# A change to a kernel

A Trainium2 kernel in Tile for eight cores. Each change is traced through the code before it is run; then its result is given, and at the end why.

## The inputs

From the reference program:

~~~python
kernel_name = 'mk_seq_postln_d1_jaxref_r8_ef3ef9'
_drawn_inputs = setup_float32
def setup_float32(seed: int=0):
    np.random.seed(seed)
    _w = jnp.asarray
    def _L0_attn_setup():
        import jax, jax.numpy as jnp
        import numpy as np
        HIDDEN = 512
        NHQ = 32
        NHKV = 8
        HEAD_DIM = HIDDEN // NHQ
        THETA = 10000.0
        def _rope(x, theta_base):
            b, h, s, d = x.shape
            inv_freq = 1.0 / theta_base ** (jnp.arange(0, d, 2, dtype=jnp.float32)[:d // 2] / d)
            freqs = jnp.arange(s, dtype=jnp.float32)[:, None] * inv_freq[None, :]
            cos = jnp.cos(freqs).astype(x.dtype)
            sin = jnp.sin(freqs).astype(x.dtype)
            x1, x2 = (x[..., :d // 2], x[..., d // 2:])
            return jnp.concatenate([x1 * cos - x2 * sin, x2 * cos + x1 * sin], axis=-1)
        key = jax.random.key(0)
        ks = jax.random.split(key, 5)
        std = 1.0 / np.sqrt(HIDDEN)
        x = jax.random.normal(ks[0], (2, 256, HIDDEN), dtype=jnp.float32)
        Wq = jax.random.normal(ks[1], (HIDDEN, HIDDEN), dtype=jnp.float32) * std
        Wk = jax.random.normal(ks[2], (HIDDEN, NHKV * HEAD_DIM), dtype=jnp.float32) * std
        Wv = jax.random.normal(ks[3], (HIDDEN, NHKV * HEAD_DIM), dtype=jnp.float32) * std
        Wo = jax.random.normal(ks[4], (HIDDEN, HIDDEN), dtype=jnp.float32) * std
        return {'x': x, 'Wq': Wq, 'Wk': Wk, 'Wv': Wv, 'Wo': Wo}
    _L0_attn_in = _L0_attn_setup()
    def _L0_ffn_setup():
        import jax, jax.numpy as jnp
        import numpy as np
        TOP_K = 2
        key = jax.random.key(0)
        k0, k1, k2 = jax.random.split(key, 3)
        B, S, D, H, E = (4, 256, 512, 512, 8)
        sc = 1.0 / np.sqrt(D).astype(np.float32)
        x = jax.random.normal(k0, (B, S, D), dtype=jnp.float32)
        W_gate = jax.random.normal(k1, (D, E), dtype=jnp.float32) * sc
        b_gate = jnp.zeros((E,), dtype=jnp.float32)
        W_e = jax.random.normal(k2, (E, D, H), dtype=jnp.float32) * sc
        b_e = jnp.zeros((E, H), dtype=jnp.float32)
        return {'x': x, 'W_gate': W_gate, 'b_gate': b_gate, 'W_e': W_e, 'b_e': b_e}
    _L0_ffn_in = _L0_ffn_setup()
    _d = {'L0_attn_x': _L0_attn_in['x'], 'L0_attn_Wq': _L0_attn_in['Wq'], 'L0_attn_Wk': _L0_attn_in['Wk'], 'L0_attn_Wv': _L0_attn_in['Wv'], 'L0_attn_Wo': _L0_attn_in['Wo'], 'L0_ffn_W_gate': _L0_ffn_in['W_gate'], 'L0_ffn_b_gate': _L0_ffn_in['b_gate'], 'L0_ffn_W_e': _L0_ffn_in['W_e'], 'L0_ffn_b_e': _L0_ffn_in['b_e']}
    _x0 = _d['L0_attn_x']
    _d['L0_attn_x'] = jax.random.normal(jax.random.fold_in(jax.random.key(0), 1), (2, 1024, 512), dtype=_x0.dtype)
    del _x0
    return _d
def setup_float32(seed=0):
    import zlib
    import numpy as np
    out = dict(_drawn_inputs(seed))
    spreads = {'L0_ffn_b_gate': (0.0, 0.1), 'L0_ffn_b_e': (0.0, 0.1)}
    factors = {}
    for name, (base, spread) in spreads.items():
        noise = np.random.default_rng([zlib.crc32(name.encode()), seed]).standard_normal(out[name].shape)
        drawn = base * np.exp(spread * noise) if base else spread * noise
        out[name] = jnp.asarray(drawn.astype(out[name].dtype))
    for name, factor in factors.items():
        out[name] = (out[name] * factor).astype(out[name].dtype)
    return out
def setup_inputs():
    return {k: jnp.asarray(v).astype(jnp.bfloat16) for k, v in setup_float32(0).items()}
~~~

## The kernel

This version passes the check below.

~~~python
from contextlib import ExitStack
import ml_dtypes
import numpy as np
import concourse.bass as bass
from concourse import mybir
from concourse.libnrt import PhysicalAddress, get_dma_mask_from_physical, logical_to_physical_core_id
BF = mybir.dt.bfloat16
F32 = mybir.dt.float32
F16 = mybir.dt.float16
ALU = mybir.AluOpType
ACTF = mybir.ActivationFunctionType
ENG = mybir.EngineType
AX = mybir.AxisListType
S, D, NH, NKV, HD, E = 1024, 512, 32, 8, 16, 8
P = 128
def input_shard_spec():
    return {"L0_attn_x": ("core_a", None, None)}
def _tables():
    inv = 1.0 / 10000.0 ** (np.arange(0, HD, 2, dtype=np.float32) / HD)
    fr = np.arange(S, dtype=np.float32)[:, None] * inv[None, :]
    cos, sin = np.cos(fr), np.sin(fr)
    cosf = np.concatenate([cos, cos], 1)
    sinf = np.concatenate([-sin, sin], 1)
    c = np.arange(256)
    kt = np.zeros((5, P, 256), np.float32)
    for i in range(5):
        tok = 4 * c + i if i < 4 else 4 * (32 * (c // 128) + c % 32) + c % 128 // 32
        for j in range(4):
            kt[i, 32 * j:32 * j + 16] = cosf[tok].T
            kt[i, 32 * j + 16:32 * j + 32] = sinf[tok].T
    qt = np.zeros((4, P, 2, 32), np.float32)
    for i in range(4):
        t = 4 * (128 * np.arange(2)[None, :] + np.arange(128)[:, None]) + i
        qt[i, :, :, :16] = cosf[t]
        qt[i, :, :, 16:] = sinf[t]
    m, j, r, g = np.ogrid[:64, :2, :4, :32]
    tm = np.stack([np.where(4 * (32 * j + g) + r <= 4 * m + i, 0.0, -1e30).reshape(64, 256) for i in range(4)])
    mk = np.zeros((4, P, 32), np.float32)
    for i in range(4):
        for r in range(4):
            for g in range(32):
                mk[i, 32 * r + g] = (4 * g + r <= 4 * np.arange(32) + i)
    return kt, qt.reshape(4, P, 64), mk, tm
def kernel(tc, ins, outs):
    nc = tc.nc
    x, out = ins["L0_attn_x"], outs[0]
    Wq, Wk, Wv, Wo = (ins["L0_attn_" + n] for n in ("Wq", "Wk", "Wv", "Wo"))
    Wg, bg, We, be = (ins["L0_ffn_" + n] for n in ("W_gate", "b_gate", "W_e", "b_e"))
    kt_np, qt_np, mk_np, tm_np = _tables()
    bfnp = ml_dtypes.bfloat16
    tab_d = nc.inline_tensor(np.concatenate([
        kt_np[:4].astype(np.float16).view(np.uint16), np.broadcast_to(kt_np[4:].astype(np.float16).view(np.uint16), (4, P, 256)),
        mk_np.astype(bfnp).view(np.uint16), qt_np.astype(np.float32).view(np.uint16)], 2), name="tables")
    tmask_d = nc.inline_tensor(tm_np.astype(bfnp), name="tmaskd")
    pid = nc.partition_id()
    ii = pid & 3
    b4 = pid & 4
    with ExitStack() as st:
        cst = st.enter_context(tc.sbuf_pool(name="cst", bufs=1))
        wk2 = st.enter_context(tc.sbuf_pool(name="wk2", bufs=2))
        ppool = st.enter_context(tc.sbuf_pool(name="pp", bufs=6))
        rpool = st.enter_context(tc.sbuf_pool(name="rp", bufs=6))
        psO = st.enter_context(tc.psum_pool(name="psO", bufs=1))
        psM = st.enter_context(tc.psum_pool(name="psM", bufs=3))
        st_ps = st.enter_context(ExitStack())
        pz = {"z": None, "s": st_ps.enter_context(tc.psum_pool(name="psS", bufs=2))}
        idf = cst.tile([P, P + 64], BF, name="ident_sb")
        ident = idf[:, 0:P]
        fold = idf[:, P:P + 64]
        x_sb = cst.tile([64, 4, D], BF, name="x_sb")
        Wk_sb = cst.tile([P, 4, 128], BF, name="Wk_sb")
        Wv_sb = cst.tile([P, 4, 128], BF, name="Wv_sb")
        Wq_sb = cst.tile([P, 4, D], BF, name="Wq_sb")
        tab = cst.tile([P, 672], mybir.dt.uint16, name="tab_sb")
        ktab = tab[:, 0:512].bitcast(F16).rearrange("p (t n) -> p t n", t=2)
        mask = tab[:, 512:544].bitcast(BF)
        qtab = tab[:, 544:672].bitcast(F32).rearrange("p (t n) -> p t n", t=2)
        xo = cst.tile([P, 2, D], BF, name="xo")
        ones = cst.tile([P, P], BF, name="ones")
        Wo_sb = cst.tile([P, 4, D], BF, name="Wo_sb")
        Wg_sb = cst.tile([P, 4, E], BF, name="Wg_sb")
        We_sb = cst.tile([P, E, 4, D], BF, name="We_sb")
        bgb = cst.tile([P, E], BF, name="bgb")
        bE = cst.tile([P, D], BF, name="bE")
        wTs = [cst.tile([P, 64], BF, name=f"wT{i}") for i in range(2)]
        avg = cst.tile([P, P], F32, name="avg")
        nb2 = cst.tile([P, 4, D], BF, name="nb2")
        warm = cst.tile([P, 512], BF, name="warm")
        scr = cst.tile([P, 1], F32, name="scr")
        mhalf = cst.tile([P, 1], F32, name="mhalf")
        half = cst.tile([P, 1], F32, name="half")
        epsc = cst.tile([P, 1], F32, name="epsc")
        nc.vector.memset(warm[:], 0.0)
        nc.vector.memset(mhalf[:], -0.5)
        xon = x.rearrange("o (t p r) d -> t p (o r) d", t=2, p=P, r=4)
        Wqv = Wq.rearrange("(p k) n -> p k n", p=P)
        def load(eng, *which):
            for w in which:
                eng.dma_start(out=dmas[w][0], in_=dmas[w][1])
        dmas = dict(
            x=(x_sb[:].rearrange("p r d -> p (r d)"), x.rearrange("o (p r) d -> p (o r) d", r=4)[0:64]),
            Wk=(Wk_sb[:], Wk.rearrange("(p k) n -> p k n", p=P)),
            xo0=(xo[:, 0:1], xon[0][:, bass.ds(ii, 1), :]), xo1=(xo[:, 1:2], xon[1][:, bass.ds(ii, 1), :]),
            Wq0=(Wq_sb[:, :, 0:256], Wqv[:, :, 0:256]), Wq1=(Wq_sb[:, :, 256:512], Wqv[:, :, 256:512]),
            tab=(tab[:], tab_d[bass.ds(ii, 1), :, :].rearrange("o p n -> (o p) n")),
            Wv=(Wv_sb[:], Wv.rearrange("(p k) n -> p k n", p=P)), Wo=(Wo_sb[:], Wo.rearrange("(k p) n -> p k n", p=P)),
            Wg=(Wg_sb[:], Wg.rearrange("(p k) n -> p k n", p=P)), be=(bE[0:E], be[:, :]),
            bg=(bgb[:], bg.rearrange("(o e) -> o e", o=1).to_broadcast([P, E])))
        for h in range(2):
            dmas[f"nb{h}"] = (nb2[64 * h:64 * h + 64], be.rearrange("(q h) n -> h q n", h=2)[h:h + 1].to_broadcast([64, 4, D]))
        for e in range(E):
            dmas[f"We{e}"] = (We_sb[:, e], We[e].rearrange("(p k) n -> p k n", p=P))
        def warmup(n, wps=None):
            if wps is None:
                wps = psM.tile([P, 512], F32, name="wps", tag="m")[:]
            for i in range(n):
                nc.tensor.matmul(wps, lhsT=warm[:, 0:P], rhs=warm[:, 0:wps.free_size()], start=True, stop=True)
        Vaug = cst.tile([P, 8, 8, 32], BF, name="Vaug")
        WkE = cst.tile([P, 4, 8, 2, HD], BF, name="WkE")
        xT = cst.tile([P, 4, 2, P], BF, name="xT")
        xq = [cst.tile([P, 4, P], BF, name=f"xq{t}") for t in range(2)]
        KT0 = cst.tile([P, 2, 2, P], BF, name="KT0")
        kvm = [cst.tile([P, 3, 64 + 64 * i], BF, name=f"kvm{i}") for i in range(2)]
        kve = [cst.tile([P, 8, 3, 64 + 64 * i], BF, name=f"kve{i}") for i in range(2)]
        sel = [cst.tile([P, 3, 2 + 2 * i, P], BF, name=f"sel{i}") for i in range(2)]
        QT = [cst.tile([P, 2, 4, P], BF, name=f"QT{t}") for t in range(2)]
        WoC = cst.tile([P, 4, D], BF, name="WoC")
        mxd = cst.tile([P, 4, 64], BF, name="mxd")
        O_tok = [cst.tile([P, D], BF, name=f"O_tok{s}") for s in range(4)]
        wmean = cst.tile([P, 4], F32, name="wmean")
        pinv = cst.tile([P, 1], BF, name="pinv")
        ninv = cst.tile([P, 1], BF, name="ninv")
        xhl = cst.tile([P, 4], F32, name="xhl")
        wtree = cst.tile([P, 2, 512], F32, name="wtree")
        junk = cst.tile([P, D], BF, name="junk")
        land = [cst.tile([64, 8, 2 if i == 0 else 1, D], BF, name=f"land{i}") for i in range(3)]
        groups = [list(range(8))]
        mine = cst.tile([1, 1], F32, name="mine")
        every = cst.tile([1, 8, 1], F32, name="every")
        good = cst.tile([1, 1], mybir.dt.int32, name="good")
        rcpA = cst.tile([64, 8, 16], F32, name="rcpA")
        nmask = cst.tile([P, 32], F32, name="nmask")
        tmask = cst.tile([64, 256], BF, name="tmask")
        shared = [l[:] for l in land]
        st_cc = st.enter_context(ExitStack())
        cc = st_cc.enter_context(tc.collective(replica_groups=groups, shared_outs=shared + [every[:]] + [k[:] for k in kve], sems=6))
        def key_rows(j, hf, hs):
            if j < 2:
                return KT0[hs, hf, j]
            return sel[0][hs, hf, j - 2] if j < 4 else sel[1][hs, hf, j - 4]
        def x_tr(r, act):
            ps = psM.tile([P, 4, 2, 64], BF, name="xps", tag="m")
            for k in range(4):
                for u in range(2):
                    nc.tensor.transpose(ps[:, k, u], x_sb[:, r + u, k::4], ident[0:64, 0:64])
            o = xT[:].rearrange("p k b (r g) -> p k r b g", r=4)
            eng = nc.scalar.copy if act else nc.vector.tensor_copy
            for u in range(2):
                eng(out=o[:, :, r + u], in_=ps[:, :, u].rearrange("p k (b g) -> p k b g", b=2))
        def xq_tr(t, act):
            ps = psM.tile([P, 4, P], BF, name="xqps", tag="m")
            for k in range(4):
                nc.tensor.transpose(ps[:, k], xo[:, t, k::4], ident)
            (nc.scalar.copy if act else nc.vector.tensor_copy)(out=xq[t][:], in_=ps[:])
        qps, qds = {}, {}
        def q_proj(t, f):
            qps[t, f] = psM.tile([P, 256], F32, name="qp", tag="m")
            for k in range(4):
                nc.tensor.matmul(qps[t, f][:], lhsT=xq[t][:, k], rhs=Wq_sb[:, k, 256 * f:256 * f + 256], start=k == 0, stop=k == 3)
        def q_rope(t, f, between=None):
            qa = wk2.tile([P, 16, HD], F32, name="qa")
            qb = wk2.tile([P, 16, HD], F32, name="qb")
            qd = qds[t, f] = wk2.tile([P, 4, 4, 2, HD], BF, name="qd")
            qpv = qps[t, f][:].rearrange("p (h d) -> p h d", h=16)
            cosb = qtab[:, t, 0:16].unsqueeze(1).to_broadcast([P, 16, HD])
            s0 = qtab[:, t, 16:24].unsqueeze(1).to_broadcast([P, 16, 8])
            s1 = qtab[:, t, 24:32].unsqueeze(1).to_broadcast([P, 16, 8])
            nc.vector.tensor_tensor(out=qa[:], in0=qpv, in1=cosb, op=ALU.mult)
            nc.vector.tensor_tensor(out=qb[:, :, 0:8], in0=qpv[:, :, 8:16], in1=s0, op=ALU.mult)
            nc.vector.tensor_tensor(out=qb[:, :, 8:16], in0=qpv[:, :, 0:8], in1=s1, op=ALU.mult)
            if between:
                between()
            nc.vector.tensor_tensor(out=qd[:, :, :, 0, :].rearrange("p q j d -> p j q d"),
                                    in0=qa[:].rearrange("p (j q) d -> p j q d", j=4),
                                    in1=qb[:].rearrange("p (j q) d -> p j q d", j=4), op=ALU.add)
            qdf = qd[:].rearrange("p q j c d -> p (q j) c d")
            nc.vector.tensor_copy(out=qdf[:, :, 1, :], in_=qdf[:, :, 0, :])
        def q_tr(t, f, act):
            qtp = psM.tile([P, 4, P], BF, name="qtp", tag="m")
            qdv = qds[t, f][:].rearrange("p q j c d -> p q (j c d)")
            for q in range(4):
                nc.tensor.transpose(qtp[:, q], qdv[:, q], ident)
            (nc.scalar.copy if act else nc.vector.tensor_copy)(out=QT[t][:, f], in_=qtp[:])
        kps = {}
        def k_proj(hf):
            kp = kps[hf] = psM.tile([P, 256], F32, name="kp", tag="m")
            for k in range(4):
                nc.tensor.matmul(kp[:], lhsT=WkE[:, k, 4 * hf:4 * hf + 4].rearrange("p g c d -> p (g c d)"),
                                 rhs=xT[:, k].rearrange("p b q -> p (b q)"), start=k == 0, stop=k == 3)
        def k_fin(hf):
            nc.vector.tensor_tensor(out=KT0[:, hf].rearrange("p b q -> p (b q)"), in0=kps[hf][:], in1=ktab[:, 1], op=ALU.mult)
        def v_proj(act):
            vp = psM.tile([P, 2, 128], F32, name="vp", tag="m")
            for jb in range(2):
                for k in range(4):
                    nc.tensor.matmul(vp[:, jb], lhsT=xT[:, k, jb], rhs=Wv_sb[:, k], start=k == 0, stop=k == 3)
            (nc.scalar.copy if act else nc.vector.tensor_copy)(out=Vaug[:, 0:2, :, 0:16].rearrange("p j g d -> p (j g) d"),
                                                               in_=vp[:].rearrange("p j (g d) -> p (j g) d", g=8))
        def kv_own(t):
            n = 64 + 64 * t
            kp = psM.tile([P, 3, n], F32, name="kvp", tag="m")
            for c in range(3):
                for k in range(4):
                    w = WkE[:, k, 4 * c:4 * c + 4].rearrange("p g c d -> p (g c d)") if c < 2 else Wv_sb[:, k]
                    nc.tensor.matmul(kp[:, c], lhsT=w, rhs=xq[t][:, k, P - n:P], start=k == 0, stop=k == 3)
            tab = ktab[:, 0, 64 + 64 * t:128 + 128 * t].unsqueeze(1).to_broadcast([P, 2, n])
            nc.vector.tensor_tensor(out=kvm[t][:, 0:2], in0=kp[:, 0:2], in1=tab, op=ALU.mult)
            nc.vector.tensor_copy(out=kvm[t][:, 2], in_=kp[:, 2])
            cc.remote_dma_broadcast_einops(kve[t][:], kvm[t][:], remote_sem=cc.sems[4 + t], repeat="R p c f -> S p R c f")
        def kv_take(t):
            cc.wait_inc(cc.sems[4 + t], 16, acquire=[kve[t][:]])
            src = kve[t][:, bass.ds(b4, 4)].rearrange("p r c (b g) -> p (c b) r g", g=32)
            nc.vector.tensor_copy(out=sel[t][:].rearrange("p c b (r g) -> p (c b) r g", r=4), in_=src)
        def v_tr(t, act):
            n = 2 + 2 * t
            ps = psM.tile([P, n, P], BF, name="vtp", tag="m")
            for b in range(n):
                nc.tensor.transpose(ps[:, b], sel[t][:, 2, b], ident)
            (nc.scalar.copy if act else nc.vector.tensor_copy)(out=Vaug[:, n:2 * n, :, 0:16].rearrange("p j g d -> p (j g) d"),
                                                               in_=ps[:].rearrange("p j (g d) -> p (j g) d", g=8))
        def wo_mean_act(k):
            nc.scalar.activation(out=junk[:], in_=Wo_sb[:, k], func=ACTF.Copy, scale=-1.0 / D, accum_out=wmean[:, k:k + 1])
        wsrc = [Wo_sb[:, 2:4]]
        def wo_mean(part):
            for i in range(1) if part == 0 else range(1, 9):
                n = 256 >> i
                nxt = wtree[:, :, 512 - 2 * n:512 - n]
                nc.gpsimd.tensor_tensor(out=nxt, in0=wsrc[0][:, :, 0:n], in1=wsrc[0][:, :, n:2 * n], op=ALU.add)
                wsrc[0] = nxt
            if part:
                nc.gpsimd.tensor_scalar(out=wmean[:, 2:4], in0=wsrc[0].rearrange("p k o -> p (k o)"), scalar1=-1.0 / D, scalar2=0.0, op0=ALU.mult, op1=ALU.add)
        def wo_center(k):
            for c in (k, k + 1):
                nc.gpsimd.tensor_scalar(out=WoC[:, c], in0=Wo_sb[:, c], scalar1=wmean[:, c:c + 1], scalar2=1.0, op0=ALU.add, op1=ALU.mult)
        def x_mean():
            mp = psM.tile([P, 4], F32, name="mp", tag="m")
            for s in range(4):
                for h in range(2):
                    for k in range(4):
                        nc.tensor.matmul(mp[64 * h:64 * h + 64, s:s + 1], lhsT=xq[s // 2][:, k, 64 * (s % 2):64 * (s % 2) + 64], rhs=ninv[:],
                                         start=k == 0, stop=k == 3)
            hi = wk2.tile([P, 4], BF, name="xhi")
            nc.vector.tensor_copy(out=hi[:], in_=mp[:])
            nc.vector.tensor_copy(out=xhl[0:64], in_=hi[0:64])
            nc.vector.tensor_tensor(out=xhl[64:128], in0=mp[64:128], in1=hi[64:128], op=ALU.subtract)
            nc.gpsimd.tensor_tensor(out=mxd[:], in0=fold.unsqueeze(1).to_broadcast([P, 4, 64]),
                                    in1=xhl[:].unsqueeze(2).to_broadcast([P, 4, 64]), op=ALU.mult)
        pts, OTt = {}, {}
        def diag_mask(eng, pt):
            pm = pt[:, :, :, 0:128].rearrange("p u q (b n) -> p (u q) b n", b=2)[:, :, :, 0:32]
            eng.tensor_tensor(out=pm, in0=pm, in1=mask.unsqueeze(1).unsqueeze(1).to_broadcast([P, 8, 2, 32]), op=ALU.mult)
        def scores(g, on_dve=False):
            s, hf, pr = g
            t, h = divmod(s, 2)
            q0 = 64 * h
            dgl = pr == s
            nB = 32 if dgl else 64
            w = 64 + nB
            sps = []
            for jp in range(2):
                sp = pz["s"].tile([P, 2, 512], F32, name="sp", tag="s")
                spv = sp[:, :, 0:4 * w].rearrange("p u (q n) -> p u q n", q=4)
                sps.append(spv)
                for b in range(2):
                    j = 2 * pr + b
                    o0, n = (0, 64) if b == 0 else (64, nB)
                    for u in range(2):
                        jj = 2 * jp + u
                        nc.tensor.matmul(spv[:, u, :, o0:o0 + n], lhsT=key_rows(j, hf, slice(32 * jj, 32 * jj + 32)),
                                         rhs=QT[t][32 * jj:32 * jj + 32, hf, :, q0 + 64 - n:q0 + 64], start=True, stop=True)
            pts[g] = []
            for jp in range(2):
                pt = ppool.tile([P, 2, 4, 128], BF, name="pt")
                nc.scalar.activation(out=pt[:, :, :, 0:w], in_=sps[jp], func=ACTF.Exp, scale=0.25)
                if dgl and not on_dve and jp == 0:
                    diag_mask(nc.gpsimd, pt)
                pts[g].append(pt)
        def pv(g):
            s, hf, pr = g
            nB = 32 if pr == s else 64
            if hf == 0 and pr == 0:
                OTt[s] = psO.tile([P, 2, 4, 64], F32, name="OTs")
            OT = OTt[s][:, hf]
            for b in range(2):
                j = 2 * pr + b
                o0, n = (0, 64) if b == 0 else (64, nB)
                for jj in range(4):
                    nc.tensor.matmul(OT[32 * jj:32 * jj + 32, :, 64 - n:64], lhsT=Vaug[:, j, 4 * hf + jj, :],
                                     rhs=pts[g][jj // 2][:, jj % 2, :, o0:o0 + n], start=j == 0, stop=j == 2 * s + 1)
        def o_fin(s, hf, act):
            ots = wk2.tile([P, 4, 64], BF, name="ots")
            (nc.scalar.copy if act else nc.vector.tensor_copy)(out=ots[:], in_=OTt[s][:, hf])
            def rest():
                otp = psM.tile([64, 4, 4, 32], BF, name="otp", tag="m")
                for q in range(4):
                    for c in (0, 32):
                        nc.tensor.transpose(otp[c:c + 32, q].rearrange("p j c -> p (j c)"), ots[:, q, c:c + 32], ident)
                rcp = rcpA[:, 2 * s + hf].rearrange("p (q j o) -> p q j o", q=4, o=1)
                nc.vector.reciprocal(out=rcp, in_=otp[:, :, :, 16:17])
                ov = O_tok[s][0:64].rearrange("p (f j q d) -> p f q j d", f=2, j=4, q=4)
                nc.vector.tensor_tensor(out=ov[:, hf], in0=otp[:, :, :, 0:16], in1=rcp.to_broadcast([64, 4, 4, 16]), op=ALU.mult)
            return rest
        def ffn(blk, tail, sums=False):
            segs = (blk,)
            W = 64
            nz = E // 2
            outs_ = [slice(0, 64), slice(64, P)]
            quad = [slice(c, c + 32) for c in range(0, P, 32)]
            y2 = land[0][:, 0, blk] if blk < 2 else land[blk - 1][:, 0, 0]
            v = {}
            def a(hs=(0, 1)):
                if hs[0] == 0:
                    v["OTn"] = wk2.tile([P, 4, W], BF, name="OTn")
                k0, n = 2 * hs[0], 2 * len(hs)
                o2 = psM.tile([P, n, W], F32, name="o2", tag="m")
                for k in range(n):
                    nc.tensor.matmul(o2[:, k], lhsT=O_tok[blk][:, 128 * (k0 + k):128 * (k0 + k) + 128], rhs=ident[:, 0:64], start=True, stop=True)
                (nc.scalar.copy if tail else nc.vector.tensor_copy)(out=v["OTn"][:, k0:k0 + n], in_=o2[:])
            def b0():
                sT = v["sT"] = psM.tile([P, 4, W], F32, name="sT", tag="m")
                own = slice(64 * (blk % 2), 64 * (blk % 2) + 64)
                nc.tensor.matmul(sT[:], lhsT=ones[:], rhs=mxd[:, blk].unsqueeze(1).to_broadcast([P, 4, 64]), start=True, stop=False)
                for k in range(4):
                    nc.tensor.matmul(sT[:, k], lhsT=xo[:, blk // 2, k::4], rhs=ident[:, own], start=False, stop=False)
                b_wo(0)
            def b_wo(hf):
                for k in range(4):
                    for c in (2 * hf, 2 * hf + 1):
                        nc.tensor.matmul(v["sT"][:, k], lhsT=WoC[:, c, k::4], rhs=v["OTn"][:, c], start=False, stop=k == 3 and c == 3)
            def b1():
                b_wo(1)
                sT = v["sT"]
                xh = v["xh"] = wk2.tile([P, 2, 4, W], BF, name="xh")
                v["sq"] = wk2.tile([P, 4, W], BF, name="sq")
                if tail:
                    for k in (0, 2):
                        nc.vector.tensor_copy(out=xh[:, 0, k:k + 2], in_=sT[:, k:k + 2])
                    nc.scalar.activation(out=v["sq"][:], in_=xh[:, 0], func=ACTF.Square)
                else:
                    nc.vector.tensor_copy(out=xh[:, 0], in_=sT[:])
                    nc.gpsimd.tensor_tensor(out=v["sq"][:], in0=xh[:, 0], in1=xh[:, 0], op=ALU.mult)
                nc.vector.tensor_tensor(out=xh[:, 1], in0=sT[:], in1=xh[:, 0], op=ALU.subtract)
            def b():
                b0()
                b1()
            def gate():
                lp = v["lp"] = psM.tile([P, E + 1], F32, name="lp", tag="m")
                for k in range(4):
                    for c, hs in enumerate(quad):
                        nc.tensor.matmul(lp[hs, E:E + 1], lhsT=v["sq"][:, k, 32 * (c % 2):32 * (c % 2) + 32], rhs=pinv[:], start=k == 0, stop=False)
                for a_ in range(2):
                    for k in range(4):
                        for c, hs in enumerate(quad):
                            nc.tensor.matmul(lp[hs, 0:E], lhsT=v["xh"][:, a_, k, 32 * (c % 2):32 * (c % 2) + 32], rhs=Wg_sb[:, k], start=False, stop=a_ == 1 and k == 3)
                sd = v["sd"] = wk2.tile([P, 1], F32, name="sd")
                if tail:
                    nc.scalar.activation(out=sd[:], in_=lp[:, E:E + 1], func=ACTF.Sqrt, bias=epsc[:])
                else:
                    ve = wk2.tile([P, 1], F32, name="ve")
                    nc.vector.tensor_scalar(out=ve[:], in0=lp[:, E:E + 1], scalar1=1e-5, scalar2=None, op0=ALU.add)
                    nc.gpsimd.tensor_tensor(out=sd[:], in0=ve[:], in1=half[:], op=ALU.pow)
            def lg():
                lg = v["lg"] = wk2.tile([P, E], F32, name="lg")
                nc.vector.scalar_tensor_tensor(out=lg[:], in0=bgb[:], scalar=v["sd"][:], in1=v["lp"][:, 0:E], op0=ALU.mult, op1=ALU.add)
            def top2(*beside):
                beside = list(beside) + [lambda: None] * 3
                lg = v["lg"]
                m8 = wk2.tile([P, 8], F32, name="m8")
                nc.vector.max(out=m8[:], in_=lg[:])
                beside[0]()
                nc.vector.memset(m8[:, 2:8], 3.0e38)
                beside[1]()
                lr = wk2.tile([P, E], F32, name="lr")
                nc.vector.match_replace(out=lr[:], in_to_replace=m8[:], in_values=lg[:], imm_value=-3.0e38)
                beside[2]()
                w = wk2.tile([P, E], F32, name="w")
                nc.vector.tensor_tensor(out=w[:], in0=lg[:], in1=lr[:], op=ALU.not_equal)
                v["wb"] = wk2.tile([P, E], BF, name="wb")
                nc.vector.tensor_scalar(out=v["wb"][:], in0=w[:], scalar1=v["sd"][:], scalar2=0.5, op0=ALU.mult, op1=ALU.mult)
                dg = v["dg"] = wk2.tile([P, nz, W], BF, name="dg")
                for h, hs in enumerate(outs_):
                    nc.gpsimd.tensor_tensor(out=dg[hs], in0=hfold[hs].unsqueeze(1).to_broadcast([64, 4, 64]),
                                            in1=w[hs, h::2].unsqueeze(2).to_broadcast([64, 4, 64]), op=ALU.mult)
            def z(p, ks=(0, 1, 2, 3)):
                if ks[0] == 0:
                    v["z", p] = (pz["z"].tile([P, D], F32, name="zz", tag="z") if tail or blk == 2 and p == 3 and pz["z"] else psM.tile([P, D], F32, name="zp", tag="m"))[:]
                zp = v["z", p]
                for k in ks:
                    for c, hs in enumerate(quad):
                        nc.tensor.matmul(zp[hs], lhsT=v["xh"][:, 0, k, 32 * (c % 2):32 * (c % 2) + 32], rhs=We_sb[:, 2 * p + c // 2, k], start=k == 0, stop=k == 3)
            def nbs():
                v["nbs"] = wk2.tile([P, D], BF, name="nbs")
                nc.gpsimd.tensor_scalar(out=v["nbs"][:], in0=nb2[:, 2], scalar1=v["sd"][:], scalar2=1.0, op0=ALU.mult, op1=ALU.mult)
            def zc(p):
                v["zc", p] = wk2.tile([P, D], BF, name="zc")
                nc.scalar.copy(out=v["zc", p][:], in_=v["z", p])
            def r(p):
                v["r", p] = rpool.tile([P, D], BF, name="r")
                if ("zc", p) in v:
                    nc.vector.tensor_tensor(out=v["r", p][:], in0=v["zc", p][:], in1=v["nbs"][:], op=ALU.max)
                    return
                nc.vector.scalar_tensor_tensor(out=v["r", p][:], in0=nb2[:, p], scalar=v["sd"][:], in1=v["z", p],
                                               op0=ALU.mult, op1=ALU.max)
            def y(p):
                for h in range(2):
                    for c in (0, 32):
                        nc.tensor.matmul(v["yh"][h][c:c + 32], lhsT=v["dg"][:, p, c:c + 32], rhs=v["r", p][:, 256 * h:256 * h + 256], start=False, stop=p == nz - 1)
            def wbias():
                wtp = psM.tile([E, W], F32, name="wtp", tag="m")
                nc.tensor.matmul(wtp[:], lhsT=v["wb"][:], rhs=hfold[:], start=True, stop=True)
                wT = v["wT"] = wTs[blk % 2]
                (nc.scalar.copy if tail else nc.vector.tensor_copy)(out=wT[0:E], in_=wtp[:])
            def y0i():
                if tail:
                    v["yh"] = [psM.tile([W, 256], F32, name="yph", tag="m")[:] for _ in range(2)]
                else:
                    v["yp"] = psM.tile([P, 256], F32, name="yp", tag="m")
                    v["yh"] = [v["yp"][hs] for hs in outs_]
                for k in range(4):
                    for h in range(2):
                        for c in (0, 32):
                            nc.tensor.matmul(v["yh"][h][c:c + 32, k::4], lhsT=v["xh"][:, 0, k, c:c + 32], rhs=ident[:, 64 * h:64 * h + 64], start=k == 0, stop=False)
            def y0b():
                for h in range(2):
                    for c in (0, 32):
                        nc.tensor.matmul(v["yh"][h][c:c + 32], lhsT=v["wT"][:, c:c + 32], rhs=bE[:, 256 * h:256 * h + 256], start=False, stop=False)
            def y0():
                y0i()
                y0b()
            def fin():
                rs = v["rs"] = wk2.tile([P, 1], F32, name="rs")
                if not tail:
                    ysb = v["ysb"] = wk2.tile([P, 256], F32, name="ysb")
                    if sums:
                        v["st"] = wk2.tile([P, 2], F32, name="st")
                        sqj = wk2.tile([P, 256], BF, name="sqj")
                        nc.scalar.activation(out=ysb[:], in_=v["yp"][:], func=ACTF.Copy, accum_out=v["st"][:, 0:1])
                        nc.scalar.activation(out=sqj[:], in_=ysb[:], func=ACTF.Square, accum_out=v["st"][:, 1:2])
                        e2()
                    else:
                        nc.scalar.copy(out=ysb[:], in_=v["yp"][:])
                    return
                bs = wk2.tile([W, 2, 6], F32, name="bst")
                mv = v["mv"] = wk2.tile([W, 2], F32, name="mv")
                v2 = wk2.tile([W, 1], F32, name="v2t")
                for h in range(2):
                    nc.vector.bn_stats(out=bs[:, h], in_=v["yh"][h])
                nc.vector.bn_aggr(out=mv[:], in_=bs[:])
                nc.scalar.activation(out=v2[:], in_=mv[:, 1:2], func=ACTF.Sqrt, bias=v["e2"][0:W])
                nc.vector.reciprocal(out=rs[0:W], in_=v2[:])
            def fin1():
                st_ = v["st"] = wk2.tile([P, 2], F32, name="st")
                bs = wk2.tile([P, 6], F32, name="bs")
                nc.vector.bn_stats(out=bs[:], in_=v["ysb"][:])
                nc.vector.bn_aggr(out=st_[:], in_=bs[:])
                e2()
                nc.vector.scalar_tensor_tensor(out=st_[:, 1:2], in0=st_[:, 0:1], scalar=st_[:, 0:1], in1=st_[:, 1:2], op0=ALU.mult, op1=ALU.add)
            def join0():
                v["sp"] = psM.tile([P, 2], F32, name="stp", tag="m")
                for hs in quad:
                    nc.tensor.matmul(v["sp"][hs], lhsT=avg[:, hs], rhs=v["st"][:], start=True, stop=True)
            def join1():
                v["mv"] = wk2.tile([P, 2], F32, name="mvj")
                nc.vector.tensor_scalar(out=v["mv"][:], in0=v["sp"][:], scalar1=1.0 / 256 if sums else 1.0, scalar2=None, op0=ALU.mult)
            def join2():
                v["v2"] = wk2.tile([P, 1], F32, name="v2")
                nc.vector.scalar_tensor_tensor(out=v["v2"][:], in0=v["mv"][:, 0:1], scalar=v["mv"][:, 0:1], in1=v["mv"][:, 1:2], op0=ALU.mult, op1=ALU.subtract)
            def join3():
                nc.vector.tensor_tensor(out=v["v2"][:], in0=v["e2"][:], in1=v["v2"][:], op=ALU.subtract)
                nc.gpsimd.tensor_tensor(out=v["rs"][:], in0=v["v2"][:], in1=mhalf[:], op=ALU.pow)
            def join():
                for f in (join0, join1, join2, join3):
                    f()
            def e2():
                v["e2"] = wk2.tile([P, 1], F32, name="e2")
                nc.vector.scalar_tensor_tensor(out=v["e2"][:], in0=v["sd"][:], scalar=1e-5, in1=v["sd"][:], op0=ALU.mult, op1=ALU.mult)
            def fin2(act=False):
                mv, rs = v["mv"], v["rs"]
                if act == "pool":
                    nm = wk2.tile([P, 1], F32, name="nm2")
                    nc.gpsimd.tensor_tensor(out=nm[:], in0=mv[:, 0:1], in1=rs[:], op=ALU.mult)
                    nc.gpsimd.tensor_scalar(out=nm[:], in0=nm[:], scalar1=-1.0, scalar2=0.0, op0=ALU.mult, op1=ALU.add)
                    for h, hs in enumerate(outs_):
                        nc.gpsimd.tensor_scalar(out=y2[:, 256 * h:256 * h + 256], in0=v["ysb"][hs], scalar1=rs[hs], scalar2=nm[hs], op0=ALU.mult, op1=ALU.add)
                    return
                if act:
                    nm = wk2.tile([P, 1], F32, name="nm2")
                    nc.gpsimd.tensor_tensor(out=nm[:], in0=mv[:, 0:1], in1=rs[:], op=ALU.mult)
                    nc.gpsimd.tensor_scalar(out=nm[:], in0=nm[:], scalar1=-1.0, scalar2=0.0, op0=ALU.mult, op1=ALU.add)
                    for h, hs in enumerate(outs_):
                        nc.scalar.activation(out=y2[:, 256 * h:256 * h + 256], in_=v["ysb"][hs], func=ACTF.Identity, bias=nm[hs], scale=rs[hs])
                    return
                if tail:
                    nm = wk2.tile([W, 1], F32, name="nm")
                    nc.vector.tensor_scalar(out=nm[:], in0=mv[:, 0:1], scalar1=rs[0:W], scalar2=-1.0, op0=ALU.mult, op1=ALU.mult)
                    nc.scalar.activation(out=y2[:, 256:512], in_=v["yh"][1], func=ACTF.Identity, bias=nm[:], scale=rs[0:W])
                    nc.vector.tensor_scalar(out=y2[:, 0:256], in0=v["yh"][0], scalar1=mv[:, 0:1], scalar2=rs[0:W], op0=ALU.subtract, op1=ALU.mult)
                    return
                for h, hs in enumerate(outs_):
                    nc.vector.tensor_scalar(out=y2[:, 256 * h:256 * h + 256], in0=v["ysb"][hs], scalar1=mv[hs, 0:1], scalar2=rs[hs], op0=ALU.subtract, op1=ALU.mult)
            L = lambda f, *a_: (lambda: f(*a_))
            d = dict(nbs=nbs, y0i=y0i, y0b=y0b, join0=join0, join1=join1, join2=join2, join3=join3, e2=e2, lg=lg, a=a, a0=L(a, (0,)), a1=L(a, (1,)), b=b, b0=b0, b1=b1, fin2a=L(fin2, True), fin2p=L(fin2, "pool"), gate=gate, top2=top2, wbias=wbias, y0=y0, fin=fin, fin1=fin1, join=join, fin2=fin2)
            for p in range(nz):
                d.update({f"z{p}a": L(z, p, (0, 1)), f"z{p}b": L(z, p, (2, 3)), f"z{p}": L(z, p), f"r{p}": L(r, p), f"c{p}": L(y, p), f"zc{p}": L(zc, p)})
            return d
        ov = out.rearrange("b (c i) d -> b c i d", i=4)
        def send(k, cc, last):
            for arm in tc.SwitchCoreId([ENG.Pool, ENG.SP] + ([ENG.Activation] if last else []), n=128):
                rank = arm.logical % 8
                phys = [logical_to_physical_core_id(arm.logical - rank + r, arm.node_id_4) for r in range(8)]
                inc = sum(bin(get_dma_mask_from_physical(phys[r], phys[0])).count("1") for r in range(1, 8))
                if rank == 0:
                    cc.wait_entry_barrier(synchronizes=[land[k][:]])
                    cc.wait_inc(cc.sems[k], inc, acquire=[land[k][:]])
                    for b in range(2):
                        for u in range(land[k].shape[2]):
                            c0 = 64 * (k + 1) if k else 64 * u
                            (nc.scalar if last and b else nc.sync).dma_start(out=ov[b, c0:c0 + 64], in_=land[k][:, 4 * b:4 * b + 4, u])
                else:
                    dst = PhysicalAddress.from_phys(logical_to_physical_core_id(arm.logical - rank, arm.node_id_4))
                    cc.remote_dma(land[k][:, rank], land[k][:, 0], remote_sem=cc.sems[k], pid=dst.pnc, routing_id=dst.rid,
                                  dma_engine_mask=get_dma_mask_from_physical(arm.pa.phys, dst.phys))
        def flag():
            cl = wk2.tile([64, 8, 16], F32, name="cl")
            okb = wk2.tile([64, 8, 16], BF, name="okb")
            nc.vector.tensor_scalar(out=cl[:], in0=rcpA[:], scalar1=1e-30, scalar2=1e25, op0=ALU.max, op1=ALU.min)
            nc.vector.tensor_tensor(out=okb[:], in0=cl[:], in1=rcpA[:], op=ALU.is_equal)
            fps = psO.tile([1, 128], F32, name="OTs")
            nc.tensor.matmul(fps[:], lhsT=ones[0:64, 0:1], rhs=okb[:].rearrange("p a b -> p (a b)"), start=True, stop=True)
            nc.vector.tensor_reduce(out=mine[:], in_=fps[:], op=ALU.add, axis=AX.X)
            cc.remote_dma_broadcast_einops(every[:], mine[:], remote_sem=cc.sems[3], repeat="R p f -> S p R f")
        def spread():
            cc.wait_inc(cc.sems[3], 16, acquire=[every[:]])
            tot = wk2.tile([1, 1], F32, name="tot")
            nc.vector.tensor_reduce(out=tot[:], in_=every[:].rearrange("p a b -> p (a b)"), op=ALU.add, axis=AX.X)
            nc.vector.tensor_copy(out=good[:], in_=tot[:])
        def row_max(s, hf):
            t, h = divmod(s, 2)
            mx = wk2.tile([64, 4, 4, 1], F32, name="mx")
            for q in range(4):
                for jj in range(4):
                    hs = slice(32 * jj, 32 * jj + 32)
                    sp = pz["s"].tile([64, 2, 512], F32, name="sp", tag="s")
                    nk = 2 * s + 2
                    for j in range(nk):
                        nc.tensor.matmul(sp[:, j // 4, 128 * (j % 4):128 * (j % 4) + 128], lhsT=QT[t][hs, hf, q, 64 * h:64 * h + 64],
                                         rhs=key_rows(j, hf, hs), start=True, stop=True)
                    spf = sp[:].rearrange("p a b -> p (a b)")
                    nc.vector.tensor_tensor(out=spf[:, 256 * s:256 * s + 256], in0=spf[:, 256 * s:256 * s + 256], in1=tmask[:], op=ALU.add)
                    nc.vector.tensor_reduce(out=mx[:, q, jj], in_=spf[:, 0:256 * s + 256], op=ALU.max, axis=AX.X)
            mt = wk2.tile([64, 4, 4, 32], BF, name="mt")
            nc.vector.memset(mt[:], 0.0)
            nc.vector.tensor_scalar(out=mx[:], in0=mx[:], scalar1=-1.0, scalar2=None, op0=ALU.mult)
            for c in range(3):
                nc.vector.tensor_copy(out=mt[:, :, :, c:c + 1], in_=mx[:])
                if c < 2:
                    nc.vector.tensor_tensor(out=mx[:], in0=mx[:], in1=mt[:, :, :, c:c + 1], op=ALU.subtract)
            mp = psM.tile([P, 4, 64], BF, name="mrp", tag="m")
            for q in range(4):
                nc.tensor.transpose(mp[:, q], mt[:, q].rearrange("p j c -> p (j c)"), ident[0:64, 0:64])
            mrows = wk2.tile([P, 4, 64], BF, name="mrows")
            nc.vector.tensor_copy(out=mrows[:], in_=mp[:])
            return mrows
        def safe_scores(g, mrows):
            s, hf, pr = g
            t, h = divmod(s, 2)
            q0 = 64 * h
            dgl = pr == s
            nB = 32 if dgl else 64
            pts[g] = []
            for jp in range(2):
                sp = pz["s"].tile([P, 2, 512], F32, name="sp", tag="s")
                spv = sp[:].rearrange("p u (q n) -> p u q n", q=4)
                for u in range(2):
                    hs = slice(64 * jp + 32 * u, 64 * jp + 32 * u + 32)
                    for b in range(2):
                        o0, n = (0, 64) if b == 0 else (64, nB)
                        nc.tensor.matmul(spv[:, u, :, o0:o0 + n], lhsT=key_rows(2 * pr + b, hf, hs), rhs=QT[t][hs, hf, :, q0 + 64 - n:q0 + 64],
                                         start=b == 0, stop=False)
                        nc.tensor.matmul(spv[:, u, :, o0:o0 + n], lhsT=ones[hs], rhs=mrows[hs, :, 64 - n:64], start=False, stop=b == 1)
                    if dgl:
                        for b in range(2):
                            pm = spv[:, u, :, 64 * b:64 * b + 32]
                            nc.vector.tensor_tensor(out=pm, in0=pm, in1=nmask.unsqueeze(1).to_broadcast([P, 4, 32]), op=ALU.add)
                pt = ppool.tile([P, 2, 4, 128], BF, name="pt")
                for b in range(2):
                    cs = slice(64 * b, 64 * b + (64 if b == 0 else nB))
                    nc.scalar.activation(out=pt[:, :, :, cs], in_=spv[:, :, :, cs], func=ACTF.Exp, scale=0.25)
                pts[g].append(pt)
        def safe():
            nc.sync.dma_start(out=tmask[:], in_=tmask_d[bass.ds(ii, 1), :, :].rearrange("o p n -> (o p) n"))
            nc.vector.tensor_scalar(out=nmask[:], in0=mask, scalar1=1.0, scalar2=1e30, op0=ALU.subtract, op1=ALU.mult)
            pz["z"] = None
            with tc.psum_pool(name="psS2", bufs=2) as pz["s"], tc.collective(replica_groups=groups, shared_outs=shared, sems=3) as c2:
                for s in range(4):
                    for hf in range(2):
                        mrows = row_max(s, hf)
                        for pr in range(s + 1):
                            safe_scores((s, hf, pr), mrows)
                            pv((s, hf, pr))
                        o_fin(s, hf, True)()
                for k in range(4):
                    p = ffn(k, False)
                    for n in "a b gate lg top2 wbias y0 z0 r0 c0 z1 r1 c1 z2 r2 c2 z3 r3 c3 fin fin1 join fin2".split():
                        p[n]()
                    if k:
                        send(k - 1, c2, False)
        def guard():
            v = nc.values_load(good[0:1, 0:1], min_val=0, max_val=65536)
            with tc.If(v != 65536):
                safe()
        def hold(*which):
            nc.gpsimd.memset(We_sb[0:1, int(which[0][2]), 0, 0:1], 0.0)
            load(nc.sync, *which)
        def nb_neg():
            for q in range(4):
                nc.gpsimd.tensor_scalar(out=nb2[:, q], in0=nb2[:, q], scalar1=-1.0, scalar2=0.0, op0=ALU.mult, op1=ALU.add)
        hfold = cst.tile([P, 64], BF, name="hfold")
        grp = [(s, hf, pr) for s in range(4) for hf in range(2) for pr in range(s + 1)]
        F = [ffn(k, k == 3, k == 2) for k in range(4)]
        plan = {}
        def pro(slot, *items):
            plan.setdefault(slot, []).extend([lambda f=f, a=a: f(*a) for f, *a in items])
        def ff(slot, k, names):
            plan.setdefault(slot, []).extend([F[k][n] for n in names.split()])
        pro("0a", (x_mean,), (wo_center, 2), (wo_center, 0), (warmup, 2))
        pro("1x", (kv_take, 0))
        pro("1a", (v_tr, 0, False), (q_proj, 1, 0), (q_rope, 1, 0))
        pro("2b", (nb_neg,), (q_tr, 1, 0, False), (q_proj, 1, 1))
        ff("2b", 0, "a")
        ff("3a", 0, "b")
        pro("4a", (q_rope, 1, 1))
        pro("5x", (kv_take, 1))
        for slot, k, names in (
                ("4a", 0, "z0 gate"), ("5a", 0, "lg r0 z1 r1"), ("5b", 0, "top2"),
                ("6a", 0, "z2 wbias r2"), ("7a", 1, "a"), ("7a", 0, "z3 r3"), ("8a", 1, "b"), ("9a", 0, "y0 c0 c1 c2 c3 fin"), ("9b", 0, "fin1"),
                ("10a", 1, "z0 gate"), ("11a", 1, "lg r0 z1 r1"), ("11b", 1, "top2"), ("11a", 0, "join"), ("12b", 0, "fin2p"),
                ("12a", 1, "z2a wbias"), ("12b", 2, "a"), ("13a", 1, "z2b r2"), ("13a", 2, "b"), ("14a", 1, "z3 r3"), ("15a", 1, "y0 c0 c1 c2 c3 fin"), ("15b", 1, "fin1"),
                ("16a", 2, "z0 gate"), ("16a", 1, "join"), ("16b", 2, "lg r0 top2"), ("17a", 2, "z1 r1"), ("17b", 1, "fin2p"),
                ("18a", 2, "z2 wbias"), ("18b", 2, "r2")):
            ff(slot, k, names)
        pro("5b", (v_tr, 1, True))
        pro("7x", (q_tr, 1, 1, False))
        with tc.manual_schedule(engines={ENG.PE, ENG.Activation, ENG.DVE, ENG.Pool, ENG.SP}):
            load(nc.scalar, "x", "Wq0", "Wk")
            load(nc.sync, "xo0", "tab", "Wq1", "Wv", "xo1")
            nc.gpsimd.memset(ident, 1.0)
            nc.gpsimd.affine_select(out=ident, in_=ident, pattern=[[1, P]], compare_op=ALU.is_equal, fill=0.0, base=0, channel_multiplier=-1)
            for h in range(2):
                hs = slice(64 * h, 64 * h + 64)
                nc.gpsimd.tensor_copy(out=fold[hs], in_=ident[hs, hs])
            nc.scalar.activation(out=scr[:], in_=mhalf[:], func=ACTF.Exp)
            nc.gpsimd.memset(Vaug[:, :, :, 16:32], 1.0)
            nc.gpsimd.memset(ones[:], 1.0)
            nc.gpsimd.memset(half[:], 0.5)
            nc.gpsimd.memset(epsc[:], 1e-5)
            nc.gpsimd.memset(ninv[:], -1.0 / D)
            nc.gpsimd.memset(pinv[:], 1.0 / D)
            warmup(6)
            nc.gpsimd.tensor_scalar(out=hfold[:], in0=fold, scalar1=0.5, scalar2=0.0, op0=ALU.mult, op1=ALU.add)
            for h in range(2):
                nc.gpsimd.tensor_copy(out=avg[:, 64 * h:64 * h + 64], in_=hfold[:])
            wkv = Wk_sb[:].rearrange("p k (g d) -> p (k g) d", g=8)
            we_ = WkE[:].rearrange("p k g c d -> p (k g) c d")
            nc.gpsimd.tensor_copy(out=we_[:, :, 0, :], in_=wkv)
            for t_ in [bE] + wTs:
                nc.gpsimd.memset(t_[:], 0.0)
            load(nc.sync, "Wo", "We0")
            for s in range(4):
                nc.gpsimd.memset(O_tok[s][64:128], 0.0)
            x_tr(0, False)
            x_tr(2, True)
            xq_tr(0, False)
            nc.vector.tensor_copy(out=we_[:, :, 1, 0:8], in_=wkv[:, :, 8:16])
            nc.vector.tensor_copy(out=we_[:, :, 1, 8:16], in_=wkv[:, :, 0:8])
            warmup(1)
            q_proj(0, 0)
            k_proj(0)
            q_rope(0, 0, lambda: k_fin(0))
            q_proj(0, 1)
            kv_own(0)
            hold("We1", "Wg", "bg", "be", "nb0", "nb1", "We2", "We3")
            q_tr(0, 0, True)
            xq_tr(1, True)
            q_rope(0, 1)
            scores(grp[0], True)
            wo_mean(0)
            k_proj(1)
            q_tr(0, 1, False)
            v_proj(True)
            wo_mean_act(0)
            wo_mean_act(1)
            k_fin(1)
            wo_mean(1)
            kv_own(1)
            hold("We4", "We5", "We6", "We7")
            rest = []
            on_dve = (0, 1, 11, 15, 19)
            for i, g in enumerate(grp[:-1]):
                s, hf, pr = g
                scores(grp[i + 1], i + 1 in on_dve)
                if pr == s:
                    if i in on_dve:
                        diag_mask(nc.vector, pts[g][0])
                    diag_mask(nc.vector, pts[g][1])
                for f in plan.get(f"{i}x", []) + rest + plan.get(f"{i}a", []):
                    f()
                pv(g)
                rest = [o_fin(s, hf, True)] if pr == s else []
                for f in plan.get(f"{i}b", []):
                    f()
        def run(k, names):
            for n in names.split():
                F[k][n]()
        with tc.manual_schedule(engines={ENG.PE, ENG.Activation, ENG.DVE, ENG.Pool}):
            diag_mask(nc.vector, pts[grp[-1]][0])
            diag_mask(nc.vector, pts[grp[-1]][1])
            send(0, cc, False)
            st_ps.close()
            pz["z"] = st_ps.enter_context(tc.psum_pool(name="psZ", bufs=4, reuse_waits="tile"))
            run(3, "a0")
            pv(grp[-1])
            rest = o_fin(3, 1, True)
            nc.scalar.activation(out=scr[:], in_=epsc[:], func=ACTF.Sqrt)
            run(2, "y0 c0")
            rest()
            run(2, "c1")
            run(3, "b0")
            run(2, "c2")
            run(3, "a1")
            run(2, "z3a")
            flag()
            run(3, "b1")
            run(2, "z3b r3")
            run(3, "z0 gate")
            run(2, "c3 fin")
            run(3, "z1 nbs lg top2 r0")
            run(3, "z2 zc2 r1")
            run(2, "join0 join1")
            run(3, "z3 r2")
            run(2, "join2 join3")
            run(3, "y0i wbias r3 c0 c1 y0b e2 c2 c3")
            run(2, "fin2p")
            send(1, cc, False)
            spread()
            run(3, "fin fin2")
            send(2, cc, True)
            st_ps.close()
            st_cc.close()
        guard()
~~~

## The check

Each version is built for the chip and then run in the instruction-level simulator with its race detector on. The run must end, and the outputs must be finite and agree with the reference within bounds. A version can fail by a data race, a semaphore race, a deadlock, NaN or inf, wrong values, a read of memory that it has not written, or a refusal by the build. The simulator fills memory that was never written with NaN and refuses most reads of bytes that still belong to an earlier tile. Tile gives a tile its slot at its first write; tiles of one tag take their slots in the order in which the code first writes them, while other ready work may be reordered; a deadlock over slots is found when the kernel is built.

## Change 1, to the kernel above

~~~diff
--- before.py
+++ after.py
@@ -642,11 +642,11 @@
         pro("4a", (q_rope, 1, 1))
         pro("5x", (kv_take, 1))
         for slot, k, names in (
-                ("4a", 0, "z0 gate"), ("5a", 0, "lg r0 z1 r1"), ("5b", 0, "top2"),
+                ("4a", 0, "z0 gate z1a"), ("5a", 0, "lg r0 z1b r1"), ("5b", 0, "top2"),
                 ("6a", 0, "z2 wbias r2"), ("7a", 1, "a"), ("7a", 0, "z3 r3"), ("8a", 1, "b"), ("9a", 0, "y0 c0 c1 c2 c3 fin"), ("9b", 0, "fin1"),
-                ("10a", 1, "z0 gate"), ("11a", 1, "lg r0 z1 r1"), ("11b", 1, "top2"), ("11a", 0, "join"), ("12b", 0, "fin2p"),
-                ("12a", 1, "z2a wbias"), ("12b", 2, "a"), ("13a", 1, "z2b r2"), ("13a", 2, "b"), ("14a", 1, "z3 r3"), ("15a", 1, "y0 c0 c1 c2 c3 fin"), ("15b", 1, "fin1"),
-                ("16a", 2, "z0 gate"), ("16a", 1, "join"), ("16b", 2, "lg r0 top2"), ("17a", 2, "z1 r1"), ("17b", 1, "fin2p"),
+                ("10a", 1, "z0 gate z1a"), ("11a", 1, "lg r0 z1b r1"), ("11b", 1, "top2"), ("11a", 0, "join"), ("12b", 0, "fin2p"),
+                ("12a", 1, "z2 wbias"), ("12b", 2, "a"), ("13a", 1, "r2"), ("13a", 2, "b"), ("14a", 1, "z3 r3"), ("15a", 1, "y0 c0 c1 c2 c3 fin"), ("15b", 1, "fin1"),
+                ("16a", 2, "z0 gate z1a"), ("16a", 1, "join"), ("16b", 2, "lg r0 top2"), ("17a", 2, "z1b r1"), ("17b", 1, "fin2p"),
                 ("18a", 2, "z2 wbias"), ("18b", 2, "r2")):
             ff(slot, k, names)
         pro("5b", (v_tr, 1, True))
~~~

### Trace

1. The hunk changes only `(slot, k, names)` entries.
 - "4a"/"5a", block 0: z1 is split. `z1a` moves behind `gate` in 4a; `z1b` stays in 5a.
 - "10a"/"11a", block 1: the same split.
 - "12a"/"13a", block 1: `z2a` becomes `z2`, and `z2b` leaves 13a.
 - "16a"/"17a", block 2: `z1a` goes behind `gate` in 16a, and `z1b r1` stays in 17a.
 
 The tiles touched are `zp`, `lp` and their neighbours, all tag "m" of `psM`. No semaphore or shape changes.

2. Do the names exist and does a split accumulate correctly? `d.update({f"z{p}a": L(z, p, (0, 1)), f"z{p}b": L(z, p, (2, 3)), ...})` covers p=1. `if ks[0] == 0:` makes the tile in the first half only. `start=k == 0` falls in the a half and `stop=k == 3` in the b half. The tile is [128, 512] F32, 2 KiB per partition, one whole bank. The Trainium skill's PSUM page says a first matmul clears bits over that bank and the quadrants it writes, so groups opened in between in other banks leave the sum intact. This closes.

3. How many slots are there? `psM = ...psum_pool(name="psM", bufs=3)`; the psM tiles in these slots all carry `tag="m"`. For blocks 0 to 2, `z` takes psM for p=0 and p=1, since `tail` is false and the other exception needs p == 3. `gate`'s `lp` is also "m". `psO` uses one bank and `psS` two tiles of 4 KiB, four banks, so all eight banks are in use with three for psM.

4. First site, i=4. The deferred `rest` of group 3 writes `otp`; DVE's reciprocal and multiply end it. `q_rope(1,1)` ends `qp`. Then z0, lp and z1 occupy the three slots. Does anything ask for a fourth before a release? `pv` uses psO, `scores` psS, and "5x" `kv_take(1)` makes no psM tile. In 5a, `lg` releases lp and `r0` releases z0, then z1b and r1 end z1. `v_tr` in 5b comes after these. No cycle.

5. Middle site, i=10. `yp` from 9a is ended by `fin`'s ScalarE copy, and block 1's `sT` by its DVE reads. z0, lp and z1 fill the slots. Slot 11a was filled first with `lg r0 z1b r1` and later with block 0's `join`, so `join0`'s `stp` tile is requested after lp, z0 and z1 have been consumed. This site also closes.

6. Slots 12 and 13: z2 is written whole in 12a, then `wtp`, then `o2` of block 2's `a` in 12b. DVE copies end wtp and o2; `r2` ends z2 before `b`'s sT in 13a. At most three are live, and r2 follows z2 in DVE's needs.

7. Last site, i=16. The order in the slot is `rest` (otp), then `("16a", 2, "z0 gate z1a")`, then `("16a", 1, "join")`. otp's readers are earlier DVE work, so it frees. After z1a the three slots hold block 2's z0, lp and z1. `join0` then runs `v["sp"] = psM.tile([P, 2], F32, name="stp", tag="m")` and its matmul: a fourth tile. Which holder can end first?
 - lp: `ve` reads it in gate, but `lg` in 16b reads `v["lp"][:, 0:E]`.
 - z0: its reader is `r0`, in 16b.
 - z1: needs `z1b` on TensorE and `r1`, both in 17a.

8. Can `lg` or `r0` run before the join? The loop is inside `tc.manual_schedule(engines={ENG.PE, ENG.Activation, ENG.DVE, ENG.Pool, ENG.SP})`, so DVE keeps the written order: join1 precedes lg and r0. join1 reads `v["sp"][:]`, produced by join0. The cycle is: join0 needs a slot, the slot needs lg or r0, those stand behind join1, and join1 needs join0. z1's release is further off, behind join0 on TensorE. Before the change, z0, lp and stp made exactly three, with join1 freeing stp.

9. The forecast is a slot deadlock at 16a, found when the kernel is built, independent of engine timing. The splits at 4a and 10a and the z2 move show no fault, and no other failure would be met earlier.

Verdict before the run: it deadlocks (chance of passing: 3 in 100).

### Result

The version deadlocked.

~~~text
concourse.bass_interp.DeadlockException: Deadlock detected!
Tile stp_1555 (needed by I-1556, InstMatmult from kernel.py::471) is waiting for a slot of tag 'm' of pool 'psM' (bufs=3); all of that tag's slots are held by lp_1493, zp_1476, zp_1546.
If the tiles on a line above must be live at the same time, raise bufs= for their tag or give some of them another tag.
Core 0, ins I-1557, InstMatmult from kernel.py::471 deadlocked waiting for instruction I-1556, InstMatmult from kernel.py::471 to start in instruction I-1557
Core 0, ins I-1558, InstMatmult from kernel.py::471 deadlocked waiting for instruction I-1556, InstMatmult from kernel.py::471 to start in instruction I-1558
Core 0, ins I-1561, InstTensorScalarPtr from kernel.py::474 deadlocked waiting for instruction I-1557, InstMatmult from kernel.py::471 to complete in instruction I-1561
Core 0, ins I-1561, InstTensorScalarPtr from kernel.py::474 deadlocked waiting for instruction I-1559, InstMatmult from kernel.py::471 to complete in instruction I-1561
Core 0, ins I-1561, InstTensorScalarPtr from kernel.py::474 deadlocked waiting for instruction 
~~~

## Trying a fix

Steps 7 and 8 found this fault: stp_1555 is the tile of `join0` at 16a, and holders zp_1476, lp_1493 and zp_1546 are block 2's z0, lp and z1. `z1a` must follow `join`, so that `join1` frees a slot; it can stay in 16a.

~~~diff
--- before.py
+++ after.py
@@ -647,5 +647,5 @@
                 ("10a", 1, "z0 gate z1a"), ("11a", 1, "lg r0 z1b r1"), ("11b", 1, "top2"), ("11a", 0, "join"), ("12b", 0, "fin2p"),
                 ("12a", 1, "z2 wbias"), ("12b", 2, "a"), ("13a", 1, "r2"), ("13a", 2, "b"), ("14a", 1, "z3 r3"), ("15a", 1, "y0 c0 c1 c2 c3 fin"), ("15b", 1, "fin1"),
-                ("16a", 2, "z0 gate z1a"), ("16a", 1, "join"), ("16b", 2, "lg r0 top2"), ("17a", 2, "z1b r1"), ("17b", 1, "fin2p"),
+                ("16a", 2, "z0 gate"), ("16a", 1, "join"), ("16a", 2, "z1a"), ("16b", 2, "lg r0 top2"), ("17a", 2, "z1b r1"), ("17b", 1, "fin2p"),
                 ("18a", 2, "z2 wbias"), ("18b", 2, "r2")):
             ff(slot, k, names)
~~~

At 16a z0, lp and stp fill three slots; `join1` waits for nothing written later and frees stp for z1. TensorE then waits at `z1a` only for `join1`. Next, `lg` and `r0` free lp and z0, and 17a finishes z1 before 18a opens two tiles. The sites at 4a, 10a and 12a recount to at most three live tiles, so a hidden second deadlock is unlikely. Chance of passing: 95 in 100.

The patched version passed the check.

The pass confirms that the new order at 16a frees a slot in time; it says nothing of a chip, where the version was not run. The patch cures the fault and keeps every split. It gives up `z1a` directly behind `gate`. "`z1a` must follow `join`" is too strong: by the code, `join` behind `lg` would find the slot of `lp` free, though no run tested that.

## Why change 1 failed

The rule is that a tile takes its tag's slot at its first write and keeps it until its last use is done. The check's description gives the first half, and the message, which lists the holders of the slots, fits the second. Before the change, the original kernel held only z0, `lp` and `stp` here, exactly three, and `join1` could read `stp` without waiting for a later reader of the other two.

On a chip. The build stops while the instructions are being ordered, so no program exists and nothing reaches a chip.

The trace in hindsight. The forecast was right, and steps 7 and 8 decided it. Step 8 leans on `tc.manual_schedule` keeping DVE's written order; its definition is not printed, but the deadlock fits that reading, since an `lg` free to run ahead of `join1` would have released `lp`. The patched version keeps the splits at 4a and 10a and the z2 move, and it passed, so the check met no fault in what steps 4 to 6 called closed. The trace named no second fault, and none appeared.

To carry over. When a tile's first write is moved earlier in a hand-ordered schedule, count the tiles of its tag alive at each first write from there to that tile's last read. Where all the slots are held, ask whether some holder's last reader can run without waiting, through its data or through the order of an engine, for the write that needs the slot.
